# A change to a kernel

A Trainium2 kernel in raw Bass. Each change is traced through the code before it is run; then its result is given, and at the end why.

## The inputs

From the reference program:

~~~python
kernel_name = 'mk_perceiver_d1_seqx_r8_d2a0ea'
~~~

The reference program's inputs, by name, type and shape:

~~~text
x: float32 [128, 32, 128]
ctx_768: float32 [128, 257, 96]
L0_xattn_Wq: float32 [128, 1024]
L0_xattn_Wk: float32 [96, 1024]
L0_xattn_Wv: float32 [96, 1024]
L0_xattn_Wo: float32 [1024, 128]
L0_xattn_bo: float32 [128]
L0_attn_mix_k: float32 [1, 1, 128]
L0_attn_mix_v: float32 [1, 1, 128]
L0_attn_mix_r: float32 [1, 1, 128]
L0_attn_W_key: float32 [128, 128]
L0_attn_W_value: float32 [128, 128]
L0_attn_W_receptance: float32 [128, 128]
L0_attn_W_output: float32 [128, 128]
L0_attn_time_decay: float32 [16]
L0_attn_time_first: float32 [16]
L0_ffn_Wr: float32 [8, 128]
L0_ffn_br: float32 [8]
L0_ffn_W1: float32 [8, 512, 128]
L0_ffn_b1: float32 [8, 512]
L0_ffn_W2: float32 [8, 128, 512]
L0_ffn_b2: float32 [8, 128]
~~~

## The kernel

This version passes the check below. Parts that the changes do not touch are left out, as marked.

~~~python
from contextlib import ExitStack
import concourse.bass as bass
from concourse import mybir
ALU = mybir.AluOpType
ACT = mybir.ActivationFunctionType
AX = mybir.AxisListType
F32 = mybir.dt.float32
F16 = mybir.dt.float16
I32 = mybir.dt.int32
U32 = mybir.dt.uint32
P = 128
EPS = 1e-5
FMAX = 3.4028234663852886e38
def wait(eng, sem, value):
    if isinstance(value, int) and value <= 0:
        return
    eng.wait_ge(sem, value)
class Chain:
    def __init__(self, eng, sem):
        self.eng, self.sem, self.base, self.count = eng, sem, 0, 0
    def at(self, base):
        self.base, self.count = base, 0
    def link(self, ins):
        self.count += 1
        ins.then_inc(self.sem, 1)
        self.eng.wait_ge(self.sem, self.base + self.count)
    def mark(self, ins):
        self.count += 1
        ins.then_inc(self.sem, 1)
def perceiver_layer_kernel(nc, x, ctx, Wq, Wk, Wv, Wo, bo, mix_k, mix_v, mix_r, W_key, W_value,
                           W_rec, W_out, decay, first, Wr, br, W1, b1, W2, b2, out):
    B, N, C = x.shape
    _, M, CC = ctx.shape
    HD = Wq.shape[1]
    H = 16
    D = HD // H
    SCALE = float(D) ** -0.5
    TOK = B * N
    G = TOK // P
    GB = P // N
# ... lines 41 to 45 left out
    NP2 = 2
    CH = 8
    CT = G // CH
    SEQ = CT * GB
    T = CT * P
    E = Wr.shape[0]
    FF = W1.shape[1]
    FC = FF // P
# ... lines 54 to 61 left out
    def sb(name, shape, dt=F32):
        return top.enter_context(nc.sbuf_tensor(name, shape, dt))
    def sem(name):
        return top.enter_context(nc.semaphore(name))
    with top:
        bank = [top.enter_context(nc.psum_tensor(f"bank{i}", [P, 512], F32)) for i in range(8)]
        R = sb("R", [P, G, RW])
        X = R[:, :, 0:C]
        identf = sb("identf", [P, P])
        one = sb("one", [P, 1])
        ident = sb("ident", [P, P], F16)
        stats = sb("stats", [P, G, 6])
        mean = sb("mean", [P, G])
        std = sb("std", [P, G])
        rst = sb("rst", [P, G])
# ... lines 77 to 82 stand in the diff
        s_stat = sem("s_stat")
        s_var = sem("s_var")
        s_std = sem("s_std")
        s_ln = sem("s_ln")
        s_out = sem("s_out")
        s_w = sem("s_w")
        s_wT = sem("s_wT")
        s_wTc = sem("s_wTc")
        s_ab = sem("s_ab")
# ... lines 92 to 100 left out
        s_ctx = [sem(f"s_ctx{i}") for i in range(NP2)]
# ... lines 102 to 106 left out
        s_z = [sem(f"s_z{i}") for i in range(NP2)]
# ... lines 108 to 125 left out
        s_Oh = sem("s_Oh")
        s_Ol = sem("s_Ol")
        s_y = sem("s_y")
        s_res = sem("s_res")
        s_w2 = sem("s_w2")
        s_w2T = sem("s_w2T")
        s_w2Tc = sem("s_w2Tc")
        s_tab = sem("s_tab")
# ... lines 134 to 141 stand in the diff
        s_w3h = sem("s_w3h")
        s_w3l = sem("s_w3l")
        s_small = sem("s_small")
        s_smallT = sem("s_smallT")
        s_ftab = sem("s_ftab")
        s_fill = sem("s_fill")
        s_row = sem("s_row")
        s_hot = sem("s_hot")
# ... lines 150 to 154 left out
        s_f = {n: sem("f_" + n) for n in ("xn", "xT", "xc", "lg", "rt")}
        s_xs = [sem(f"s_xs{u}") for u in range(4)]
        s_store = [sem(f"s_store{u}") for u in range(4)]
        s_t = {n: sem("t_" + n) for n in ("xn", "xT", "xh", "xl", "h", "hr", "hh", "hl", "y", "yb", "out")}
# ... lines 159 to 188 left out
        Tl = asb("Tl", [P, NP2, MC, Q], F16)
        L12 = asb("L12", [LR, NP2, P], F16)
        Oh = asb("Oh", [CC, NP2, H, P], F16)
        Ol = asb("Ol", [CC, NP2, H, P], F16)
        warena = ExitStack()
        wq_r = warena.enter_context(nc.sbuf_tensor("wq_r", [P, HD], F32))
        wk_r = warena.enter_context(nc.sbuf_tensor("wk_r", [CC, HD], F32))
        wv_r = warena.enter_context(nc.sbuf_tensor("wv_r", [CC, HD], F32))
        wo_r = warena.enter_context(nc.sbuf_tensor("wo_r", [P, H // 2, C], F32))
        wqT = warena.enter_context(nc.sbuf_tensor("wqT", [P, H // 2, P], F32))
        wkT = warena.enter_context(nc.sbuf_tensor("wkT", [P, H // 2, CC], F32))
        wvT = warena.enter_context(nc.sbuf_tensor("wvT", [P, H // 2, CC], F32))
        warena.close()
        arena.close()
# ... lines 203 to 235 stand in the diff
        W1h = lsb("W1h", [P, E, FF], F16)
        W1l = lsb("W1l", [P, E, FF], F16)
        W2h = lsb("W2h", [P, E, FF], F16)
        W2l = lsb("W2l", [P, E, FF], F16)
        wrr = lsb("wrr", [E, C])
        wrT = lsb("wrT", [P, E])
        brb = lsb("brb", [P, E])
        b1r = lsb("b1r", [E * FC, P])
        b1T = lsb("b1T", [P, E * FC])
        b2b = lsb("b2b", [P, E, C + 1])
        desc = lsb("desc", [P, E])
# ... lines 247 to 259 left out
        run = lsb("run", [P, G, E])
        before = lsb("before", [P, G, E])
# ... lines 262 to 351 left out
        def exists(n, last=B):
            return not isinstance(n, int) or 0 <= n < last
# ... lines 354 to 386 left out
        def act_step(it, j):
# ... lines 388 to 393 left out
            for t in range(QT):
                if exists(n + 1):
# ... lines 396 to 398 left out
                    nc.scalar.activation(Pe[:, n_par(j + 1), t, :], bank[SB[t]][:, 0:M], ACT.Exp,
                                         bias=nmax[:, n_par(j + 1), t:t + 1],
# ... lines 401 to 403 left out
            if exists(n - 1):
# ... lines 405 to 407 left out
                nc.scalar.activation(Oh[:, ((j - 1) // GB) % NP2, :, ((j - 1) % GB) * N:((j - 1) % GB + 1) * N],
                                     bank[6][0:CC, :].rearrange("p (h t) -> p h t", h=H), ACT.Copy).then_inc(s_Oh, 1)
        def q_view(buf, par, c):
            return buf[:, par, :, c * P:(c + 1) * P].rearrange("p b (h t) -> p h b t", h=QT)
        def act_q(k, par, c):
            wait(nc.scalar, s_q, k + 1)
            wait(nc.scalar, s_S, QT * (k - c) - QT * GB)
            nc.scalar.activation(q_view(qh, par, c), bank[3][0:CC, :].rearrange("p (h b t) -> p h b t", h=QT, b=GB),
                                 ACT.Copy).then_inc(s_qh, 1)
        def dve_q(k, par, c):
            wait(nc.vector, s_qh, k + 1)
            nc.vector.tensor_tensor(q_view(ql, par, c), bank[3][0:CC, :].rearrange("p (h b t) -> p h b t", h=QT, b=GB),
                                    q_view(qh, par, c), ALU.subtract).then_inc(s_ql, 1)
        def dve_step(it, j):
# ... lines 422 to 424 left out
            for kind, t in (("max", 0), ("max", 1), ("low", 0), ("max", 2), ("low", 1), ("max", 3)):
                if kind == "low" and exists(n - 1):
                    wait(nc.vector, s_Th, MC * (n - 1) + t + 1)
                    nc.vector.tensor_tensor(Tl[:, n_par(j - 1), t, :], bank[4 + t][:, :], Th[:, n_par(j - 1), t, :],
                                            ALU.subtract).then_inc(s_Tl, 1)
# ... lines 430 to 435 left out
            if exists(n + 1):
                wait(nc.vector, s_exp, QT * (n + 2))
                wait(nc.vector, s_pn, n)
                nc.vector.reciprocal(rsum[:, n_par(j + 1), :], sums[:, n_par(j + 1), :]).then_inc(s_rs, 1)
# ... lines 440 to 443 left out
            if exists(n - 1):
                wait(nc.vector, s_Oh, n)
                sl = (slice(None), ((j - 1) // GB) % NP2, slice(None), slice(((j - 1) % GB) * N, ((j - 1) % GB + 1) * N))
                nc.vector.tensor_tensor(Ol[sl], bank[6][0:CC, :].rearrange("p (h t) -> p h t", h=H), Oh[sl],
                                        ALU.subtract).then_inc(s_Ol, 1)
            if jj == 1 and exists(g - 1, G):
                wait(nc.vector, s_y, g)
                tile = X[:, bass.ds(g - 1, 1), :].rearrange("p o c -> p (o c)")
                nc.vector.tensor_tensor(tile, tile, bank[3][:, 0:C], ALU.add).then_inc(s_res, 1)
# ... lines 453 to 464 left out
        def pool_step(it, j):
            n, g, jj, gp = where(it, j)
            if exists(n + 1):
                wait(nc.gpsimd, s_rs, n + 2)
                wait(nc.gpsimd, s_T, MC * n)
                par = n_par(j + 1)
# ... lines 471 to 476 left out
                nc.gpsimd.tensor_tensor(e12[:, par, 0:R3:2, :], lastcol.unsqueeze(1).broadcast_to([P, 2, QT]),
                                        one[:, 0:1].unsqueeze(2).broadcast_to([P, 2, QT]), ALU.mult).then_inc(s_ehi, 1)
                wait(nc.gpsimd, s_ehi, n + 2)
                nc.gpsimd.tensor_tensor(e12[:, par, 1, :], lastcol, e12[:, par, 0, :], ALU.subtract).then_inc(s_elo, 1)
            if exists(n + 4):
                if (j + 4) % GB == 0:
                    wait(nc.gpsimd, s_ctx[((j + 4) // GB) % NP2], 32 * (it + 1 + ((j + 4) // GB - ((j + 4) // GB) % NP2) // NP2))
                pool_prep(n + 4, (j + 4) % NC8, ((j + 4) // GB) % NP2, (j + 4) % GB)
        def pipeline(eng, step):
            for j in range(-1, 7):
                step(0, j)
            with eng.Fori(1, B // 8 - 1) as it:
                for j in range(-1, 7):
                    step(it, j)
            for j in range(-1, 10):
                step(B // 8 - 1, j)
        def over_chunks(eng):
            def run(body):
                body(0)
# ... lines 496 to 501 stand in the diff
            with eng.Fori(3, NT // UN) as it:
                for u in range(-3, UN - 3):
                    step(it, u)
            for u in range(UN - 3, UN + 3):
                step(NT // UN - 1, u)
        LS = G + 6 + 5
        def dve_stats(chain, base):
            @over_chunks(nc.vector)
            def _(i):
                for t in range(CT):
                    nc.vector.bn_stats(stats[:, bass.ds(CT * i + t, 1), :].rearrange("p o s -> p (o s)"),
                                       X[:, bass.ds(CT * i + t, 1), :].rearrange("p o c -> p (o c)"))\
                        .then_inc(chain.sem, 1)
            chain.at(base + G)
            nc.vector.wait_ge(chain.sem, base + G)
# ... lines 517 to 522 left out
        def dve_rstd(chain, phase):
            nc.vector.tensor_tensor(varp[:, :], varp[:, :], tmpv[:, :], ALU.add).then_inc(s_var, 1)
# ... lines 525 to 534 left out
        def dve_norm(i, par, s):
            for t in range(CT):
                k = CT * i + t
                last = nc.vector.tensor_scalar(xn[:, par, t, :], X[:, bass.ds(k, 1), :].rearrange("p o c -> p (o c)"),
                                               mean[:, bass.ds(k, 1)],
                                               rst[:, bass.ds(k, 1)], ALU.subtract, ALU.mult)
            last.then_inc(s, 1)
        def pe_norm_T(par, b, s):
            for t in range(CT):
                last = nc.tensor.transpose(bank[b][:, t * P:(t + 1) * P], xn[:, par, t, :], identf[:, :])
            last.then_inc(s, 1)
        @block.sync
        def _(sp):
            sp.dma_start(X[:, :, :], xt_dram).then_inc(s_x, 16)
            sp.dma_start(wq_r[:, :], Wq).then_inc(s_w, 16)
            sp.dma_start(wk_r[:, :], Wk).then_inc(s_w, 16)
            sp.dma_start(wv_r[:, :], Wv).then_inc(s_w, 16)
            sp.dma_start(wo_r[:, :, :], Wo.rearrange("(a p) c -> p a c", p=P)).then_inc(s_w, 16)
            sp.dma_start(bob[:, :], bo.rearrange("(o c) -> o c", o=1).broadcast_to([P, C])).then_inc(s_bo, 16)
            sp.dma_start(c256[:, :], ctx[:, LAST, :]).then_inc(s_c256, 16)
            sp.wait_ge(s_raw0, 2)
            def load_ctx(g, par):
                b0 = GB * g
                wait(sp, s_clo, GB * (g - 1))
                sp.dma_start(raw[:, par, :, 0:MC, :], ctx_main[:, bass.ds(b0, GB), :, :]).then_inc(s_ctx[par], 16)
                sp.dma_start(raw[0:1, par, :, MC, :], ctx[bass.ds(b0, GB), LAST:M, :].rearrange("b o c -> o b c"))\
                    .then_inc(s_ctx[par], 16)
            def load_z(g, par):
                wait(sp, s_PV, GB * (g - 1))
                for t in range(QT):
                    sp.dma_start(Z[t:LR:QT, par, :, t, :], zdram[:, bass.ds(GB * g, GB), :]).then_inc(s_z[par], 16)
            load_ctx(0, 0)
            load_ctx(1, 1)
            sp.wait_ge(s_ch, 2)
            for r, part in enumerate((c256h, c256h, c256l)):
                sp.dma_start(zdram[r], part[:, :]).then_inc(s_zd, 16)
# ... lines 571 to 581 stand in the diff
                sp.dma_start(mix[:, i:i + 1], col(m)).then_inc(s_w2, 16)
# ... lines 583 to 588 stand in the diff
            sp.dma_start(b2b[:, :, 0:C], b2.rearrange("(o e) d -> o e d", o=1).broadcast_to([P, E, C])).then_inc(s_w3, 16)
            sp.wait_ge(s_ftab, 8)
            sp.dma_start(sorted_rows.rearrange("(t p) c -> p t c", p=P),
                         fill[:, :].unsqueeze(1).broadcast_to([P, NT, RW])).then_inc(s_fill, 16)
            @over_chunks(sp)
            def _(i):
                wait(sp, s_w3T, 2 * i)
                sp.dma_start(w1r[:, :, :], W1[bass.ds(i, 1)].rearrange("e (f p) d -> p (e f) d", p=P)).then_inc(s_w3r, 16)
                sp.dma_start(w2fr[:, :], W2[bass.ds(i, 1)].rearrange("e d f -> d (e f)")).then_inc(s_w3r, 16)
            sp.wait_ge(s_sorted, 16 * G)
            def load_tile(s, u):
                wait(sp, s_t["xn"], s - UN + 1)
                wait(sp, s_t["yb"], s - UN + 1)
                sp.dma_start(xs[:, u, :], sorted_rows[bass.ds(P * s, P), :]).then_inc(s_xs[u], 16)
# ... lines 603 to 607 left out
            for u in range(UN):
                sp.wait_ge(s_store[u], 16 * (NT // UN))
        @block.gpsimd
        def _(pool):
            nc.gpsimd.memset(identf[:, :], 0.0).then_inc(s_id, 1)
# ... lines 613 to 616 left out
            nc.gpsimd.affine_select(out=identf[:, :], in_=identf[:, :], compare_op=ALU.not_equal, fill=1.0,
                                    base=0, pattern=[[-1, P]], channel_multiplier=1).then_inc(s_const, 1)
            pool.wait_ge(s_const, 1)
            nc.gpsimd.tensor_copy(ident[:, :], identf[:, :]).then_inc(s_const, 1)
            pool.wait_ge(s_const, 2)
            pool.wait_ge(s_c256, 16)
            nc.gpsimd.tensor_copy(c256h[:, :], c256[:, :]).then_inc(s_ch, 1)
            pool.wait_ge(s_ch, 1)
            nc.gpsimd.tensor_tensor(c256l[:, :], c256[:, :], c256h[:, :], ALU.subtract).then_inc(s_ch, 1)
            pool.wait_ge(s_ctx[0], 32)
            for b in range(GB - 1):
                pool_prep(b, b, 0, b)
            pool.wait_ge(s_bo, 16)
# ... lines 630 to 652 stand in the diff
            nc.gpsimd.memset(b2b[:, :, C:C + 1], 0.0).then_inc(s_ftab, 1)
            nc.gpsimd.memset(fill[:, :], 0.0).then_inc(s_ftab, 1)
            nc.gpsimd.iota(kk[:, :, :], pattern=[[0, E], [P, G]], base=0, channel_multiplier=0,
                           allow_small_or_imprecise_dtypes=True).then_inc(s_ftab, 1)
            nc.gpsimd.iota(ti[:, :, :], pattern=[[1, NT], [0, E]], base=0, channel_multiplier=0,
                           allow_small_or_imprecise_dtypes=True).then_inc(s_ftab, 1)
            pool.wait_ge(s_ftab, 7)
            nc.gpsimd.iota(fill[:, C:C + 1], pattern=[[1, 1]], base=FAR, channel_multiplier=1,
                           allow_small_or_imprecise_dtypes=True).then_inc(s_ftab, 1)
            nc.gpsimd.iota(R[:, :, C], pattern=[[P, G]], base=0, channel_multiplier=1,
                           allow_small_or_imprecise_dtypes=True).then_inc(s_ftab, 1)
# ... lines 664 to 682 stand in the diff
            pool.wait_ge(s_te, 1)
            for g in range(G):
                nc.gpsimd.indirect_dma_start(sorted_rows, bass.IndirectOffsetOnAxis(ap=pos[:, g:g + 1], axis=0),
                                             R[:, g, :], None, bounds_check=NT * P - 1).then_inc(s_sorted, 16)
            def pool_tile(it, u):
                s = UN * it + u
                if exists(s - 3, NT):
                    wait(pool, s_t["out"], s - 2)
                if exists(s + 1, NT):
                    w = (u + 1) % UN
                    e = pool.value_load(tei[0:1, bass.ds(s + 1, 1)], min_val=0, max_val=E - 1)
                    wait(pool, s_xs[w], 16 * (it + 1 + (u + 1) // UN))
                    pool.wait_ge(s_w3, 32)
                    nc.gpsimd.tensor_tensor(yb[:, w, :], xs[:, w, 0:C + 1],
# ... lines 697 to 705 left out
        def _(act):
            act_std(1)
            for k in range(6):
                act.wait_ge(s_wT, k + 1)
                dst, w = ((wqT, P), (wkT, CC), (wvT, CC))[k // 2]
# ... lines 711 to 713 left out
            for k in range(8):
                act.wait_ge(s_ab, k + 1)
                if k < 4:
                    nc.scalar.activation(heads(Ahi, k),
                                         bank[2 + k % 2][:, 0:4 * CC].rearrange("p (a c) -> p a c", a=4), ACT.Copy,
                                         scale=SCALE).then_inc(s_abh, 1)
# ... lines 720 to 724 left out
            def _(i):
                act.wait_ge(s_x1T, i + 1)
                nc.scalar.activation(x1h[:, bass.ds(T * i, T)], bank[4][:, :], ACT.Copy).then_inc(s_x1h, 1)
            for c in range(QT):
                act_q(c, 0, c)
            pipeline(nc.scalar, act_step)
            act_std(2)
            act.wait_ge(s_smallT, 1)
            nc.scalar.activation(wrT[:, :], bank[0][:, 0:E], ACT.Copy).then_inc(s_smallT, 1)
            nc.scalar.activation(b1T[:, :], bank[0][:, E:E + E * FC], ACT.Copy).then_inc(s_smallT, 1)
            act.wait_ge(s_w2T, 1)
            nc.scalar.activation(w2T[:, :, :].rearrange("p a c -> p (a c)"), bank[1][:, :], ACT.Copy).then_inc(s_w2Tc, 1)
            act.wait_ge(s_w2, 16 * (7 + 2 * HS))
            nc.scalar.activation(nlw[:, :], dcy[:, :], ACT.Exp).then_inc(s_texp, 1)
            act.wait_ge(s_tdve, 1)
# ... lines 740 to 760 stand in the diff
                wait(act, s_f["rt"], i - 1)
                nc.scalar.activation(x3T[:, i % 2, :], bank[4 * (i % 2)][:, :], ACT.Copy).then_inc(s_f["xc"], 1)
            act.wait_ge(s_te, 1)
            act.wait_ge(s_f["lg"], CH)
            def act_tile(it, u):
                s = UN * it + u
                if exists(s, NT):
                    v = u % 2
                    e = act.value_load(tei[0:1, bass.ds(s, 1)], min_val=0, max_val=E - 1)
# ... lines 770 to 772 left out
                    for f in range(FC):
                        last = nc.scalar.activation(hr[:, v, f, :], bank[2 + v][:, f * P:(f + 1) * P], ACT.Relu,
                                                    bias=b1T[:, bass.ds(FC * e + f, 1)])
                    last.then_inc(s_t["hr"], 1)
                if exists(s + 2, NT):
                    wait(act, s_t["h"], s + 1)
                    wait(act, s_t["xT"], s + 3)
                    nc.scalar.activation(xsh[:, u % 2, :], bank[u % 2][:, 0:P], ACT.Copy).then_inc(s_t["xh"], 1)
                if exists(s, NT):
                    wait(act, s_t["y"], s - 3)
                    wait(act, s_t["hr"], s + 1)
                    nc.scalar.activation(hh[:, u % UN, :, :], hr[:, u % 2, :, :], ACT.Copy).then_inc(s_t["hh"], 1)
            over_tiles(act, act_tile)
        @block.tensor
        def _(pe):
# ... lines 788 to 798 left out
            for k in range(8):
                wait(pe, s_abl, k - 1)
                for a in range(4):
                    lo, pair = (k % 2) * D, (k % 4) // 2 * 4 + a
# ... lines 803 to 810 left out
            def _(i):
                pe.wait_ge(s_xn1, i + 1)
                wait(pe, s_x1l, i)
                pe_norm_T(0, 4, s_x1T)
            pe.wait_ge(s_x1l, CH)
            pe.wait_ge(s_abl, 8)
            pe_ctxT(0, 0, 0)
            for c in range(QT):
                pe_q(c, c, slice(0, P))
            pe.wait_ge(s_ql, QT)
            pipeline(nc.tensor, pe_step)
            pe.wait_ge(s_res, G)
            pe.wait_ge(s_w2, 16 * (7 + 2 * HS))
            for a in range(4):
                last = nc.tensor.transpose(bank[1][:, a * P:(a + 1) * P], w2r[:, a, :], identf[:, :])
            last.then_inc(s_w2T, 1)
            pe.wait_ge(s_small, 32)
            nc.tensor.transpose(bank[0][:, 0:E], wrr[:, :], identf[0:E, 0:E])
# ... lines 829 to 861 stand in the diff
                    wait(pe, s_f["xc"], i - 1)
                    pe_norm_T(i % 2, 4 * (i % 2), s_f["xT"])
                if i:
                    k = i - 1
                    pe.wait_ge(s_f["xc"], k + 1)
                    wait(pe, s_f["lg"], k - 1)
                    for t in range(CT):
                        last = nc.tensor.matmul(bank[1 + 4 * (k % 2)][:, t * E:(t + 1) * E],
# ... lines 870 to 872 left out
            for k, m in enumerate((tri, onesh)):
# ... lines 874 to 881 left out
            def pe_tile(it, u):
                s = UN * it + u
                v = u % 2
                if exists(s, NT):
# ... lines 886 to 888 left out
                    pe.wait_ge(s_w3l, 2 * E)
# ... lines 890 to 895 left out
                if exists(s + 2, NT):
                    wait(pe, s_t["xn"], s + 3)
                    wait(pe, s_t["xl"], s + 1)
                    nc.tensor.transpose(bank[v][:, 0:P], xsn[:, v, :], identf[:, :]).then_inc(s_t["xT"], 1)
                if exists(s - 2, NT):
# ... lines 901 to 904 left out
                    pe.wait_ge(s_w3l, 2 * E)
# ... lines 906 to 913 left out
        def _(dve):
# ... lines 915 to 918 left out
            for k in range(8):
                dve.wait_ge(s_abh, k + 1)
                if k < 4:
                    nc.vector.scalar_tensor_tensor(heads(Alo, k), bank[2 + k % 2][:, 0:4 * CC].rearrange("p (a c) -> p a c", a=4),
                                                   SCALE, heads(Ahi, k), ALU.mult, ALU.subtract).then_inc(s_abl, 1)
                else:
                    nc.vector.tensor_tensor(heads(Blo, k - 4), bank[2 + k % 2][0:CC, :].rearrange("p (a c) -> p a c", a=4),
                                            heads(Bhi, k - 4), ALU.subtract).then_inc(s_abl, 1)
            @over_chunks(dve)
            def _(i):
                wait(dve, s_x1T, i)
                dve_norm(i, 0, s_xn1)
                dve.wait_ge(s_x1h, i + 1)
                nc.vector.tensor_tensor(x1l[:, bass.ds(T * i, T)], bank[4][:, :], x1h[:, bass.ds(T * i, T)],
                                        ALU.subtract).then_inc(s_x1l, 1)
# ... lines 934 to 937 left out
            pipeline(nc.vector, dve_step)
            dve.wait_ge(s_res, G)
            base = LS
            dve_stats(chain, base)
            dve_rstd(chain, 2)
            dve.wait_ge(s_w2, 16 * (7 + 2 * HS))
            chain.link(nc.vector.tensor_scalar(omm[:, :], mix[:, :], -1.0, 1.0, ALU.mult, ALU.add))
            dve.wait_ge(s_texp, 1)
# ... lines 946 to 1002 stand in the diff
            nc.vector.tensor_copy(R[:, :, C + 1], mean[:, :]).then_inc(s_row, 1)
            nc.vector.tensor_copy(R[:, :, C + 2], rst[:, :]).then_inc(s_row, 1)
            dve.wait_ge(s_w3, 32)
            dve_norm(0, 0, s_f["xn"])
            for i in range(CH):
                if i + 1 < CH:
                    wait(dve, s_f["xT"], i)
                    dve_norm(i + 1, (i + 1) % 2, s_f["xn"])
                dve.wait_ge(s_f["rt"], i + 1)
                nc.vector.tensor_tensor(lg[:, CT * i:CT * (i + 1), :],
                                        bank[1 + 4 * (i % 2)][:, 0:CT * E].rearrange("p (t e) -> p t e", e=E),
                                        brb[:, :].unsqueeze(1).broadcast_to([P, CT, E]), ALU.add)\
                    .then_inc(s_f["lg"], 1)
            dve.wait_ge(s_f["lg"], CH)
# ... lines 1017 to 1029 left out
            dve.wait_ge(s_route, r.count)
# ... lines 1031 to 1048 left out
            def dve_tile(it, u):
# ... lines 1050 to 1056 left out
                if exists(s + 3, NT):
                    v, w = (u + 1) % 2, (u + 3) % UN
                    wait(dve, s_xs[w], 16 * (it + 1 + (u + 3) // UN))
                    wait(dve, s_t["xT"], s + 2)
                    nc.vector.tensor_scalar(xsn[:, v, :], xs[:, w, 0:C], xs[:, w, C + 1:C + 2], xs[:, w, C + 2:C + 3],
                                            ALU.subtract, ALU.mult).then_inc(s_t["xn"], 1)
# ... lines 1063 to 1067 left out
                if exists(s - 2, NT):
                    v, w = u % 2, (u - 2) % UN
                    wait(dve, s_t["yb"], s - 1)
                    wait(dve, s_store[w], 16 * (it + (u - 2) // UN))
# ... lines 1072 to 1098 left out
~~~

## The check

Each version is built for the chip and then run in the instruction-level simulator with its race detector on. The run must end, and the outputs must be finite and agree with the reference within bounds. A version can fail by a data race, a semaphore race, a deadlock, NaN or inf, wrong values, a read of memory that it has not written, or a refusal by the build. The simulator fills memory that was never written with NaN and refuses most reads of bytes that still belong to an earlier tile.

## Change 1, to the kernel above

~~~diff
--- before.py
+++ after.py
@@ -77,6 +77,20 @@
         tmpv = sb("tmpv", [P, G])
         varp = sb("varp", [P, G])
         xn = sb("xn", [P, 2, CT, C])
+        w2r = sb("w2r", [P, 4, C])
+        w2T = sb("w2T", [P, 4, C])
+        w2a = sb("w2a", [P, 3, C])
+        w2b = sb("w2b", [P, 3, C])
+        mix = sb("mix", [P, 3])
+        omm = sb("omm", [P, 3])
+        dcy = sb("dcy", [P, 2])
+        nlw = sb("nlw", [P, 2])
+        nlw2 = sb("nlw2", [P, 2])
+        tt = sb("tt", [P, N + 1])
+        apw = sb("apw", [P, N + 1])
+        iap = sb("iap", [P, N + 1])
+        blk = sb("blk", [P, P])
+        onesn = sb("onesn", [P, N])
         s_id = sem("s_id")
         s_const = sem("s_const")
         s_x = sem("s_x")
@@ -134,8 +148,8 @@
         s_texp = sem("s_texp")
         s_tdve = sem("s_tdve")
         s_ln2 = sem("s_ln2")
-        s_m = {n: sem("m_" + n) for n in ("xn", "xT", "xc", "tmp", "mix", "kvr", "ek", "er", "er1", "sum",
-                                          "cs", "st", "o", "y", "res", "ch")}
+        s_m = {n: sem("m_" + n) for n in ("w", "zero", "xn", "xT", "xc", "k", "v", "r", "ek", "er", "er1", "sum", "esum",
+                                          "ekv", "fab", "cs", "st", "rec", "o", "y", "res", "ch")}
         s_w3 = sem("s_w3")
         s_w3r = sem("s_w3r")
         s_w3T = sem("s_w3T")
@@ -203,33 +217,21 @@
         late = ExitStack()
         def lsb(name, shape, dt=F32):
             return late.enter_context(nc.sbuf_tensor(name, shape, dt))
-        w2r = lsb("w2r", [P, 4, C])
-        w2T = lsb("w2T", [P, 4, C])
-        mix = lsb("mix", [P, 3])
-        omm = lsb("omm", [P, 3])
-        dcy = lsb("dcy", [P, 2])
-        nlw = lsb("nlw", [P, 2])
-        nlw2 = lsb("nlw2", [P, 2])
-        tt = lsb("tt", [P, N + 1])
-        apw = lsb("apw", [P, N + 1])
-        iap = lsb("iap", [P, N + 1])
-        blk = lsb("blk", [P, P])
-        onesn = lsb("onesn", [P, N])
-        xT33 = lsb("xT33", [P, SEQ, N + 1])
-        tmp3 = lsb("tmp3", [P, 3, T])
-        xm3 = lsb("xm3", [P, 3, T])
-        ek = lsb("ek", [P, T])
-        er = lsb("er", [P, T])
-        dmx = lsb("dmx", [P, T])
-        ekv = lsb("ekv", [P, T])
+        xT33 = lsb("xT33", [P, 2, SEQ, N + 1])
+        ek = lsb("ek", [P, 2, T])
+        er = lsb("er", [P, 2, T])
+        er1 = lsb("er1", [P, 2, T])
+        esum = lsb("esum", [P, 2, T])
+        ekv = lsb("ekv", [P, 2, T])
         fab = lsb("fab", [P, 2, T])
         cs = lsb("cs", [P, 2, SEQ, N + 1])
         sraw = lsb("sraw", [P, 2, T])
         scl = lsb("scl", [P, 2, T])
         sst = lsb("sst", [P, 2, T])
-        num = lsb("num", [P, T])
+        num = lsb("num", [P, 2, T])
         den = lsb("den", [P, T])
-        rec = lsb("rec", [P, T])
+        den1 = lsb("den1", [P, T])
+        rec = lsb("rec", [P, 2, T])
         oT = lsb("oT", [P, T])
         w1r = lsb("w1r", [P, FC, C])
         w2fr = lsb("w2fr", [P, FF])
@@ -496,6 +498,20 @@
                 with eng.Fori(1, CH) as i:
                     body(i)
             return run
+        def time(a):
+            return a.rearrange("p (s n) -> p s n", n=N)
+        def over_seqs(a):
+            return a.unsqueeze(1).broadcast_to([P, SEQ, N])
+        def over_pairs(step):
+            def run(eng):
+                for u in range(-2, 2):
+                    step(0, u)
+                with eng.Fori(1, CH // 2 - 1) as it:
+                    for u in range(2):
+                        step(it, u)
+                for u in range(4):
+                    step(CH // 2 - 1, u)
+            return run
         def over_tiles(eng, step):
             for u in range(-3, 2 * UN + 1):
                 step(0, u)
@@ -571,11 +587,6 @@
             sp.wait_ge(s_zd, 16 * R3)
             load_z(0, 0)
             load_z(1, 1)
-            with sp.Fori(1, G // 2) as i:
-                for par in range(NP2):
-                    load_ctx(2 * i + par, par)
-                    load_z(2 * i + par, par)
-            sp.wait_ge(s_res, G)
             for i, w in enumerate((W_key, W_value, W_rec, W_out)):
                 sp.dma_start(w2r[:, i, :], w).then_inc(s_w2, 16)
             for i, m in enumerate((mix_k, mix_v, mix_r)):
@@ -583,6 +594,11 @@
             for i, v in enumerate((decay, first)):
                 for a in range(HS):
                     sp.dma_start(dcy[a:P:HS, i:i + 1], v.rearrange("(h o) -> h o", o=1)).then_inc(s_w2, 16)
+            with sp.Fori(1, G // 2) as i:
+                for par in range(NP2):
+                    load_ctx(2 * i + par, par)
+                    load_z(2 * i + par, par)
+            sp.wait_ge(s_res, G)
             sp.dma_start(wrr[:, :], Wr).then_inc(s_small, 16)
             sp.dma_start(b1r[:, :], b1.rearrange("e (f p) -> (e f) p", p=P)).then_inc(s_small, 16)
             sp.dma_start(brb[:, :], br.rearrange("(o e) -> o e", o=1).broadcast_to([P, E])).then_inc(s_w3, 16)
@@ -630,23 +646,23 @@
             pool.wait_ge(s_xn1, CH)
             nc.gpsimd.tensor_tensor(X[:, :, :], X[:, :, :], bob[:, :].unsqueeze(1).broadcast_to([P, G, C]), ALU.add)\
                 .then_inc(s_bo, 1)
-            pipeline(nc.gpsimd, pool_step)
-            pool.wait_ge(s_res, G)
             nc.gpsimd.iota(tt[:, :], pattern=[[1, N + 1]], base=0, channel_multiplier=0,
                            allow_small_or_imprecise_dtypes=True).then_inc(s_tab, 1)
-            nc.gpsimd.iota(desc[:, :], pattern=[[-1, E]], base=E, channel_multiplier=0,
-                           allow_small_or_imprecise_dtypes=True).then_inc(s_tab, 1)
-            nc.gpsimd.memset(xT33[:, :, :], 0.0).then_inc(s_tab, 1)
-            nc.gpsimd.memset(cs[:, :, :, :], 0.0).then_inc(s_tab, 1)
             nc.gpsimd.memset(onesn[:, :], 1.0).then_inc(s_tab, 1)
             nc.gpsimd.memset(blk[:, :], 1.0).then_inc(s_tab, 1)
-            pool.wait_ge(s_tab, 6)
+            pool.wait_ge(s_tab, 3)
             bv = blk[:, :].rearrange("p (h a) -> p h a", a=HS)
             nc.gpsimd.affine_select(out=bv, in_=bv, compare_op=ALU.is_ge, fill=0.0, base=0,
                                     pattern=[[-HS, H], [0, HS]], channel_multiplier=1).then_inc(s_tab, 1)
-            pool.wait_ge(s_tab, 7)
+            pool.wait_ge(s_tab, 4)
             nc.gpsimd.affine_select(out=bv, in_=bv, compare_op=ALU.is_ge, fill=0.0, base=HS - 1,
                                     pattern=[[HS, H], [0, HS]], channel_multiplier=-1).then_inc(s_tab, 1)
+            pipeline(nc.gpsimd, pool_step)
+            pool.wait_ge(s_res, G)
+            nc.gpsimd.memset(xT33[:, :, :, 0:1], 0.0).then_inc(s_m["zero"], 1)
+            nc.gpsimd.memset(cs[:, :, :, 0:1], 0.0).then_inc(s_m["zero"], 1)
+            nc.gpsimd.iota(desc[:, :], pattern=[[-1, E]], base=E, channel_multiplier=0,
+                           allow_small_or_imprecise_dtypes=True).then_inc(s_m["zero"], 1)
             nc.gpsimd.memset(tri[:, :], 1.0).then_inc(s_ftab, 1)
             nc.gpsimd.memset(onesh[:, :], 1.0).then_inc(s_ftab, 1)
             nc.gpsimd.memset(onesr[:, :], 1.0).then_inc(s_ftab, 1)
@@ -664,19 +680,28 @@
             pool.wait_ge(s_ftab, 9)
             nc.gpsimd.affine_select(out=tri[:, :], in_=tri[:, :], compare_op=ALU.is_gt, fill=0.0, base=0,
                                     pattern=[[1, P]], channel_multiplier=-1).then_inc(s_ftab, 1)
-            @over_chunks(nc.gpsimd)
-            def _(i):
-                pool.wait_ge(s_tdve, 1)
-                pool.wait_ge(s_m["xc"], i + 1)
-                for k in range(3):
-                    last = nc.gpsimd.tensor_tensor(tmp3[:, k, :].rearrange("p (s n) -> p s n", n=N), xT33[:, :, 0:N],
-                                                   omm[:, k:k + 1].unsqueeze(2).broadcast_to([P, SEQ, N]), ALU.mult)
-                last.then_inc(s_m["tmp"], 1)
-                for k in range(2):
-                    pool.wait_ge(s_m["cs"], 2 * i + k + 1)
-                    nc.gpsimd.tensor_tensor(sraw[:, k, :].rearrange("p (s n) -> p s n", n=N), cs[:, k, :, 0:N],
-                                            apw[:, 0:N].unsqueeze(1).broadcast_to([P, SEQ, N]), ALU.mult)\
-                        .then_inc(s_m["st"], 1)
+            def pool_mix(it, u):
+                s, p = 2 * it + u, u % 2
+                if exists(s, CH):
+                    for k in range(2):
+                        wait(pool, s_m["ch"], 7 * (s - 1) + k + 3)
+                        wait(pool, s_m["cs"], 2 * s + k + 1)
+                        nc.gpsimd.tensor_tensor(time(sraw[:, k, :]), cs[:, k, :, 0:N], over_seqs(apw[:, 0:N]), ALU.mult)\
+                            .then_inc(s_m["st"], 1)
+                if exists(s + 1, CH):
+                    q = 1 - p
+                    wait(pool, s_m["cs"], 2 * s + 2)
+                    wait(pool, s_m["ekv"], s + 2)
+                    nc.gpsimd.tensor_tensor(time(fab[:, 0, :]), time(ekv[:, q, :]), over_seqs(iap[:, 1:N + 1]), ALU.mult)\
+                        .then_inc(s_m["fab"], 1)
+                    wait(pool, s_m["esum"], s + 2)
+                    nc.gpsimd.tensor_tensor(time(fab[:, 1, :]), time(esum[:, q, :]), over_seqs(iap[:, 1:N + 1]), ALU.mult)\
+                        .then_inc(s_m["fab"], 1)
+                if exists(s, CH):
+                    wait(pool, s_m["y"], s)
+                    wait(pool, s_m["rec"], s + 1)
+                    nc.gpsimd.tensor_tensor(oT[:, :], num[:, p, :], rec[:, p, :], ALU.mult).then_inc(s_m["o"], 1)
+            over_pairs(pool_mix)(pool)
             pool.wait_ge(s_fill, 16)
             pool.wait_ge(s_row, 2)
             pool.wait_ge(s_pos, 1)
@@ -740,21 +765,35 @@
             act.wait_ge(s_tab, 1)
             nc.scalar.activation(apw[:, :], tt[:, :], ACT.Exp, scale=nlw2[:, 0:1])\
                 .then_inc(s_texp, 1)
-            @over_chunks(act)
-            def _(i):
-                act.wait_ge(s_m["xT"], i + 1)
-                wait(act, s_m["mix"], i)
-                nc.scalar.activation(xT33[:, :, 1:N + 1], bank[0][:, :].rearrange("p (s n) -> p s n", n=N), ACT.Copy)\
-                    .then_inc(s_m["xc"], 1)
-                act.wait_ge(s_m["kvr"], 3 * i + 1)
-                wait(act, s_m["res"], i)
-                nc.scalar.activation(ek[:, :], bank[1][:, :], ACT.Exp).then_inc(s_m["ek"], 1)
-                act.wait_ge(s_m["kvr"], 3 * i + 3)
-                nc.scalar.activation(er[:, :], bank[3][:, :], ACT.Exp, scale=-1.0).then_inc(s_m["er"], 1)
-                for k, dst in enumerate((W1h, W2h)):
-                    act.wait_ge(s_w3T, 2 * i + k + 1)
-                    nc.scalar.activation(dst[:, bass.ds(i, 1), :].rearrange("p o f -> p (o f)"), bank[6 + k][:, :],
-                                         ACT.Copy).then_inc(s_w3h, 1)
+            act.wait_ge(s_m["zero"], 1)
+            def act_mix(it, u):
+                s, p = 2 * it + u, u % 2
+                if exists(s + 1, CH):
+                    q = 1 - p
+                    wait(act, s_m["fab"], 2 * s)
+                    wait(act, s_m["rec"], s)
+                    wait(act, s_m["sum"], s + 2)
+                    nc.scalar.activation(esum[:, q, :], bank[4][:, :], ACT.Copy).then_inc(s_m["esum"], 1)
+                    wait(act, s_m["er1"], s)
+                    wait(act, s_m["r"], s + 2)
+                    nc.scalar.activation(er[:, q, :], bank[3][:, :], ACT.Exp, scale=-1.0).then_inc(s_m["er"], 1)
+                if exists(s + 2, CH):
+                    wait(act, s_m["r"], s + 1)
+                    wait(act, s_m["xT"], s + 3)
+                    nc.scalar.activation(xT33[:, p, :, 1:N + 1], time(bank[0][:, :]), ACT.Copy).then_inc(s_m["xc"], 1)
+                if exists(s + 1, CH):
+                    wait(act, s_m["er"], s + 2)
+                    nc.scalar.activation(er1[:, q, :], er[:, q, :], ACT.Copy, bias=1.0).then_inc(s_m["er1"], 1)
+                if exists(s + 2, CH):
+                    wait(act, s_m["ekv"], s + 1)
+                    wait(act, s_m["k"], s + 3)
+                    nc.scalar.activation(ek[:, p, :], bank[1][:, :], ACT.Exp).then_inc(s_m["ek"], 1)
+                if exists(s, CH):
+                    for k, dst in enumerate((W1h, W2h)):
+                        wait(act, s_w3T, 2 * s + k + 1)
+                        nc.scalar.activation(dst[:, bass.ds(s, 1), :].rearrange("p o f -> p (o f)"), bank[6 + k][:, :],
+                                             ACT.Copy).then_inc(s_w3h, 1)
+            over_pairs(act_mix)(act)
             act_std(3)
             for i in range(CH):
                 act.wait_ge(s_f["xT"], i + 1)
@@ -829,33 +868,45 @@
             nc.tensor.transpose(bank[0][:, E:E + E * FC], b1r[:, :], identf[0:E * FC, 0:E * FC]).then_inc(s_smallT, 1)
             pe.wait_ge(s_w2Tc, 1)
             pe.wait_ge(s_smallT, 3)
-            pe.wait_ge(s_tab, 8)
-            @over_chunks(pe)
-            def _(i):
-                pe.wait_ge(s_m["xn"], i + 1)
-                pe_norm_T(0, 0, s_m["xT"])
-                for k in range(3):
-                    pe.wait_ge(s_m["mix"], i + 1)
-                    nc.tensor.matmul(bank[1 + k][:, :], w2T[:, k, :], xm3[:, k, :], start=True, stop=True)\
-                        .then_inc(s_m["kvr"], 1)
-                pe.wait_ge(s_m["ek"], i + 1)
-                nc.tensor.matmul(bank[4][:, :], blk[:, :], ek[:, :], start=True, stop=True).then_inc(s_m["sum"], 1)
-                pe.wait_ge(s_m["o"], i + 1)
-                for t in range(CT):
-                    last = nc.tensor.matmul(bank[5][:, t * P:(t + 1) * P], oT[:, t * P:(t + 1) * P], w2T[:, 3, :],
-                                            start=True, stop=True)
-                last.then_inc(s_m["y"], 1)
-                pe.wait_ge(s_w3r, 32 * (i + 1))
-                wait(pe, s_w3l, 2 * i)
-                for f in range(FC):
-                    last = nc.tensor.transpose(bank[6][:, f * P:(f + 1) * P],
-                                               w1r[:, f, :], identf[:, :])
-                last.then_inc(s_w3T, 1)
-                for f in range(FC):
-                    last = nc.tensor.transpose(bank[7][:, f * P:(f + 1) * P],
-                                               w2fr[:, f * P:(f + 1) * P],
-                                               identf[:, :])
-                last.then_inc(s_w3T, 1)
+            pe.wait_ge(s_tab, 5)
+            pe.wait_ge(s_m["w"], 6)
+            def mix_product(k, b, p, s):
+                for w, lo, first in ((w2a, 1, True), (w2b, 0, False)):
+                    last = nc.tensor.matmul(bank[b][:, :], w[:, k, :], xT33[:, p, :, lo:lo + N], start=first, stop=not first)
+                last.then_inc(s, 1)
+            def pe_mix(it, u):
+                s, p = 2 * it + u, u % 2
+                if exists(s + 2, CH):
+                    wait(pe, s_m["xc"], s + 2)
+                    wait(pe, s_m["xn"], s + 3)
+                    pe_norm_T(p, 0, s_m["xT"])
+                if exists(s + 1, CH):
+                    wait(pe, s_m["er"], s + 1)
+                    mix_product(2, 3, 1 - p, s_m["r"])
+                if exists(s + 2, CH):
+                    wait(pe, s_m["ek"], s + 2)
+                    wait(pe, s_m["xc"], s + 3)
+                    mix_product(0, 1, p, s_m["k"])
+                    wait(pe, s_m["ekv"], s + 2)
+                    mix_product(1, 2, p, s_m["v"])
+                    wait(pe, s_m["esum"], s + 2)
+                    wait(pe, s_m["ek"], s + 3)
+                    nc.tensor.matmul(bank[4][:, :], blk[:, :], ek[:, p, :], start=True, stop=True).then_inc(s_m["sum"], 1)
+                if exists(s, CH):
+                    wait(pe, s_w3r, 32 * (s + 1))
+                    wait(pe, s_w3l, 2 * s)
+                    for k, w in enumerate((w1r[:, :, :].rearrange("p f c -> p (f c)"), w2fr)):
+                        for f in range(FC):
+                            last = nc.tensor.transpose(bank[6 + k][:, f * P:(f + 1) * P], w[:, f * P:(f + 1) * P],
+                                                       identf[:, :])
+                        last.then_inc(s_w3T, 1)
+                    wait(pe, s_m["res"], s)
+                    wait(pe, s_m["o"], s + 1)
+                    for t in range(CT):
+                        last = nc.tensor.matmul(bank[5][:, t * P:(t + 1) * P], oT[:, t * P:(t + 1) * P], w2T[:, 3, :],
+                                                start=True, stop=True)
+                    last.then_inc(s_m["y"], 1)
+            over_pairs(pe_mix)(pe)
             for i in range(CH + 1):
                 if i < CH:
                     pe.wait_ge(s_f["xn"], i + 1)
@@ -946,57 +997,62 @@
             nc.vector.tensor_scalar(nlw2[:, :], nlw[:, :], -1.0, None, ALU.mult).then_inc(s_tdve, 1)
             dve.wait_ge(s_texp, 2)
             chain.link(nc.vector.reciprocal(iap[:, :], apw[:, :]))
-            dve.wait_ge(s_tab, 8)
-            m = Chain(dve, s_m["ch"])
-            per = 12
-            @over_chunks(dve)
-            def _(i):
-                m.at(per * i)
-                dve_norm(i, 0, s_m["xn"])
-                dve.wait_ge(s_m["tmp"], i + 1)
-                for k in range(3):
-                    last = nc.vector.scalar_tensor_tensor(xm3[:, k, :].rearrange("p (s n) -> p s n", n=N),
-                                                          xT33[:, :, 1:N + 1], mix[:, k:k + 1],
-                                                          tmp3[:, k, :].rearrange("p (s n) -> p s n", n=N),
-                                                          ALU.mult, ALU.add)
-                last.then_inc(s_m["mix"], 1)
-                v3 = lambda a: a.rearrange("p (s n) -> p s n", n=N)
-                inv = iap[:, 1:N + 1].unsqueeze(1).broadcast_to([P, SEQ, N])
-                dve.wait_ge(s_m["ek"], i + 1)
-                dve.wait_ge(s_m["kvr"], 3 * i + 2)
-                m.link(nc.vector.tensor_tensor(ekv[:, :], ek[:, :], bank[2][:, :], ALU.mult))
-                m.mark(nc.vector.tensor_tensor(v3(fab[:, 0, :]), v3(ekv[:, :]), inv, ALU.mult))
-                dve.wait_ge(s_m["sum"], i + 1)
-                m.link(nc.vector.tensor_tensor(v3(fab[:, 1, :]), v3(bank[4][:, :]), inv, ALU.mult))
-                wait(dve, s_m["st"], 2 * i)
-                for k in range(2):
-                    for s in range(SEQ):
-                        last = nc.vector.tensor_tensor_scan(cs[:, k, s, 1:N + 1], onesn[:, :],
-                                                            fab[:, k, s * N:(s + 1) * N], 0.0, ALU.mult, ALU.add)
-                    last.then_inc(s_m["cs"], 1)
-                for k in range(2):
-                    dve.wait_ge(s_m["st"], 2 * i + k + 1)
-                    m.link(nc.vector.tensor_scalar(scl[:, k, :], sraw[:, k, :], -FMAX, FMAX, ALU.max, ALU.min))
-                    m.link(nc.vector.scalar_tensor_tensor(sst[:, k, :], sraw[:, k, :], FMAX, scl[:, k, :],
-                                                          ALU.is_le, ALU.mult))
-                m.mark(nc.vector.scalar_tensor_tensor(num[:, :], ekv[:, :], nlw[:, 1:2], sst[:, 0, :], ALU.mult, ALU.add))
-                m.link(nc.vector.scalar_tensor_tensor(den[:, :], bank[4][:, :], nlw[:, 1:2], sst[:, 1, :],
-                                                      ALU.mult, ALU.add))
-                m.link(nc.vector.tensor_scalar(dmx[:, :], den[:, :], 1e-6, None, ALU.max))
-                dve.wait_ge(s_m["er"], i + 1)
-                m.link(nc.vector.scalar_tensor_tensor(rec[:, :], er[:, :], 1.0, dmx[:, :], ALU.add, ALU.mult))
-                m.link(nc.vector.reciprocal(den[:, :], rec[:, :]))
-                nc.vector.tensor_tensor(oT[:, :], num[:, :], den[:, :], ALU.mult).then_inc(s_m["o"], 1)
-                assert m.count == per
-                dve.wait_ge(s_m["y"], i + 1)
-                xc = X[:, bass.ds(CT * i, CT), :]
-                nc.vector.tensor_tensor(xc, xc, bank[5][:, :].rearrange("p (t c) -> p t c", t=CT), ALU.add)\
-                    .then_inc(s_m["res"], 1)
-                for k, (hi, lo) in enumerate(((W1h, W1l), (W2h, W2l))):
-                    dve.wait_ge(s_w3h, 2 * i + k + 1)
-                    e = (slice(None), bass.ds(i, 1), slice(None))
-                    nc.vector.tensor_tensor(lo[e].rearrange("p o f -> p (o f)"), bank[6 + k][:, :],
-                                            hi[e].rearrange("p o f -> p (o f)"), ALU.subtract).then_inc(s_w3l, 1)
+            dve.wait_ge(s_w2Tc, 1)
+            for k in range(3):
+                nc.vector.tensor_scalar(w2a[:, k, :], w2T[:, k, :], mix[:, k:k + 1], None, ALU.mult).then_inc(s_m["w"], 1)
+                nc.vector.tensor_scalar(w2b[:, k, :], w2T[:, k, :], omm[:, k:k + 1], None, ALU.mult).then_inc(s_m["w"], 1)
+            dve.wait_ge(s_m["zero"], 3)
+            def dve_mix(it, u):
+                s, p = 2 * it + u, u % 2
+                if exists(s + 2, CH):
+                    wait(dve, s_m["xT"], s + 1)
+                    dve_norm(s + 2, p, s_m["xn"])
+                if exists(s + 1, CH):
+                    q = 1 - p
+                    wait(dve, s_m["o"], s)
+                    wait(dve, s_m["ek"], s + 2)
+                    wait(dve, s_m["v"], s + 2)
+                    nc.vector.tensor_tensor(ekv[:, q, :], ek[:, q, :], bank[2][:, :], ALU.mult).then_inc(s_m["ekv"], 1)
+                if exists(s - 1, CH):
+                    wait(dve, s_m["y"], s)
+                    xc = X[:, bass.ds(CT * (s - 1), CT), :]
+                    nc.vector.tensor_tensor(xc, xc, bank[5][:, :].rearrange("p (t c) -> p t c", t=CT), ALU.add)\
+                        .then_inc(s_m["res"], 1)
+                if exists(s, CH):
+                    ch = lambda n: wait(dve, s_m["ch"], 7 * s + n)
+                    for k in range(2):
+                        wait(dve, s_m["st"], 2 * s + k + 1)
+                        nc.vector.tensor_scalar(scl[:, k, :], sraw[:, k, :], -FMAX, FMAX, ALU.max, ALU.min)\
+                            .then_inc(s_m["ch"], 1)
+                    for k in range(2):
+                        ch(1 + k)
+                        nc.vector.scalar_tensor_tensor(sst[:, k, :], sraw[:, k, :], FMAX, scl[:, k, :],
+                                                       ALU.is_le, ALU.mult).then_inc(s_m["ch"], 1)
+                    ch(4)
+                    nc.vector.scalar_tensor_tensor(den[:, :], esum[:, p, :], nlw[:, 1:2], sst[:, 1, :], ALU.mult, ALU.add)\
+                        .then_inc(s_m["ch"], 1)
+                    nc.vector.scalar_tensor_tensor(num[:, p, :], ekv[:, p, :], nlw[:, 1:2], sst[:, 0, :], ALU.mult, ALU.add)\
+                        .then_inc(s_m["ch"], 1)
+                    wait(dve, s_m["er1"], s + 1)
+                    ch(5)
+                    nc.vector.scalar_tensor_tensor(den1[:, :], den[:, :], 1e-6, er1[:, p, :], ALU.max, ALU.mult)\
+                        .then_inc(s_m["ch"], 1)
+                    ch(7)
+                    nc.vector.reciprocal(rec[:, p, :], den1[:, :]).then_inc(s_m["rec"], 1)
+                    for k, (hi, lo) in enumerate(((W1h, W1l), (W2h, W2l))):
+                        wait(dve, s_w3h, 2 * s + k + 1)
+                        e = (slice(None), bass.ds(s, 1), slice(None))
+                        nc.vector.tensor_tensor(lo[e].rearrange("p o f -> p (o f)"), bank[6 + k][:, :],
+                                                hi[e].rearrange("p o f -> p (o f)"), ALU.subtract).then_inc(s_w3l, 1)
+                if exists(s + 1, CH):
+                    for k in range(2):
+                        wait(dve, s_m["st"], 2 * s + k + 1)
+                        wait(dve, s_m["fab"], 2 * s + k + 3)
+                        for b in range(SEQ):
+                            last = nc.vector.tensor_tensor_scan(cs[:, k, b, 1:N + 1], onesn[:, :],
+                                                                fab[:, k, b * N:(b + 1) * N], 0.0, ALU.mult, ALU.add)
+                        last.then_inc(s_m["cs"], 1)
+            over_pairs(dve_mix)(dve)
             dve.wait_ge(s_m["res"], CH)
             dve_stats(chain, base + LS + 2)
             dve_rstd(chain, 3)
~~~

### Trace

1. Diff in order.
 - w2r, w2T, mix, omm, dcy, nlw, nlw2, tt, apw, iap, blk, onesn move from `late` to `top`; w2a and w2b are new.
 - s_m loses tmp, mix and kvr, and gains w, zero, k, v, r, esum, ekv, fab, rec.
 - xT33, ek, er, er1, esum, ekv, num, rec get two slots; xm3, tmp3, dmx go; den1 is new.
 - over_pairs and its helpers are added.
 - sync: s_w2 loads move ahead of the ctx loop.
 - pool: tt/onesn/blk tables move before `pipeline`, s_tab ends at 5, zero counts 3, pool_mix is new.
 - act_mix, pe_mix and dve_mix replace the chunk loops, over banks 0-7.

2. Sizes. `bank[6]` split by H=16 gives N=32; then GB=4, T=512, CT=4, G=32, SEQ=16. The `top` growth is about 8.2 KiB per partition. The new mix buffers in `late` come to about 58 KiB and the four W tensors to 32 KiB. The full total cannot be formed, because allocations are left out. What is printed stands well under 208 KiB.

3. Trips. over_pairs gives s=-2..1, then it=1,2 gives s=2..5, then s=6..9. For symbolic `it`, `exists` is always true: s+2 is at most 7 and s-1 at least 1, so every index is valid. Parity u%2 equals s%2, with u=-1 giving 1.

4. Are the moved tables written before use? tt is the first s_tab increment, and act waits 1. blk needs both affine_selects, counts 4 and 5; PE waits 5. DVE no longer waits on s_tab for onesn. However, pool waited `s_tab, 3` before its zero increments, and DVE waits zero 3. desc is the third zero increment, so that wait covers it too. The w2 loads target `top` memory, which no attention buffer overlays, and their count of 4+3+2*HS matches `7 + 2 * HS`.

5. w2a/w2b: DVE waits `s_w2Tc, 1`, and omm was linked by the chain. Six increments match PE's `s_m["w"], 6`. Arithmetic: w2T has input channels on partitions, so scaling by mix and omm per partition equals mixing x. lo=1 selects the current token with mix, lo=0 the previous with omm. The start/stop pair forms one group per whole bank. The moving view is 16x32 = 512 elements against 512 output columns, with dim 0 the partitions. Does column 0 of xT33 hold zeros? act waits zero 1, and PE waits xc, so yes.

6. First trips for deadlock.
 - s=-2: DVE norms tile 0; PE transposes it; act copies xT33[0], xc=1; PE issues k and v; act makes ek=1; PE issues sum=1.
 - s=-1: DVE norms tile 1, then ekv 0 (ek>=1, v>=1 hold). PE transposes tile 1, then r 0. act does esum 0, er 0, xc=2, er1 0; PE issues k 1; act makes ek=2. PE v 1 waits ekv>=1, which is met. Pool makes fab=2, and the DVE scans give cs=2.
 - s=0: PE does r 1, k 2, v 2 (ekv>=2), sum 2 (esum>=2, ek>=3), weight transposes, then o>=1. Pool makes st=2, fab=4, then needs rec>=1. DVE reaches rec from st>=2 and er1>=1. After that DVE needs w3h, which act gives after w3T, and PE issued w3T before its o wait. No cycle.

7. Middle trip s=3. PE: xc>=5, xn>=6; er>=4; ek>=5; ekv>=5; esum>=5. act esum for tile 4: fab>=6, rec>=3, sum>=5. DVE ekv for tile 4: o>=3, ek>=5, v>=5, all from the previous step or earlier in this one. Scan for tile 4: st>=7,8 and fab>=9,10; pool issues those after cs>=8, which DVE gave at the end of s=2. Closed.

8. Last trips. At s=7 PE skips its first three blocks and needs o>=8, res>=7; the latter comes from DVE at s=7 after y>=7. At s=8 DVE adds tile 7 on y>=8. `s_m["ch"]` ends at 56, seven per tile. Nothing waits above a produced count.

9. Is every two-slot buffer free when rewritten?
 - xT33[p]: act waits r>=s+1, and PE's r of tile s follows its k and v; the TensorE page of the Trainium skill says matmuls complete in program order.
 - ek[p]: ekv>=s+1, and sum>=s+2 was taken in act's first block.
 - er[q]: er1>=s. er1[q] and esum[q]: rec>=s, with esum's pool reader closed by fab>=2s.
 - ekv[q]: o>=s. This follows rec, hence num, and pool's earlier fab product on the same partitions and cores.
 - num and rec slots: also o>=s, from tile s-1, beyond the tile s-2 needed.

10. Single buffers. fab is rewritten after cs>=2s+2. cs is rewritten after st>=2s+k+1. sraw[k] waits `7 * (s - 1) + k + 3`: for k=0 that is sst0, count 3; for k=1 it is sst1, count 4. oT waits y>=s. Inside DVE, ch(1+k), ch(4), ch(5) and ch(7) cover scl, sst, den and den1. The VectorE page of the Trainium skill names a semaphore among the cures for stale same-engine reads after writes.

11. Does DVE read esum[p] without a wait on esum? Its scan for that tile waited fab>=2s+2, and pool's second fab product waited on esum. Ordered. Pool's iap and apw reads lie behind ekv and cs, increments DVE makes after its texp wait and iap link.

12. PSUM: bank0 by xc, bank1 by ek, bank2 by ekv, bank3 by er, bank4 by esum, bank5 by res, banks 6/7 by w3l, each at the previous tile's count. esum replaces the DVE reads of bank4. In phase 3, PE's xn waits follow DVE's `res, CH`, so banks 1, 4 and 5 are drained. Closed.

13. Operands: pool touches only SBUF. `ACT.Copy` with bias=1.0 gives er+1 by the documented affine form. `max(den,1e-6)*er1` is the old product. The chain still has two links (omm, iap), so `base + LS + 2` holds.

14. No fault was found. The riskiest new access is the rewrite of ekv[q] while pool and DVE may still read it; `wait(dve, s_m["o"], s)` closes it. Leftover risks are unprinted allocation space and the builder's view of the 3-D moving operand. The forecast is a pass.

Verdict before the run: it passes the check (chance of passing: 85 in 100).

### Result

The version passed the check.

## Why change 1 passed

A near version failed with a data race:

~~~text
RaceCondition: Single-core race (core 0)
READ(ek) without proper synchronization with prior op WRITE(ek) which is Activation instruction #1055, but this READ is only synchronized with Activation instructions through #1054.
Prior Instruction I-1946 : ACT Activation wait:S[m_k]>=1 out=[dt.float32@ek_set:[[1024, 128], [1, 512]]] in=[dt.float32@bank1_set:[[512, 128], [1, 512]], 0, 1, 0] func=ActivationFunctionType.Exp  update:S[m_ek]++1
Current Instruction I-8172 : DVE TensorTensor wait:S[m_v]>=1 out=[dt.float32@ekv_set:[[1024, 128], [1, 512]]] in=[dt.float32@ek_set:[[1024, 128], [1, 512]], dt.float32@bank2_set:[[512, 128], [1, 512]]] op=AluOpType.mult  update:S[m_ekv]++1
~~~

From that version to this one:

~~~diff
--- before.py
+++ after.py
@@ -1011,4 +1011,5 @@
                     q = 1 - p
                     wait(dve, s_m["o"], s)
+                    wait(dve, s_m["ek"], s + 2)
                     wait(dve, s_m["v"], s + 2)
                     nc.vector.tensor_tensor(ekv[:, q, :], ek[:, q, :], bank[2][:, :], ALU.mult).then_inc(s_m["ekv"], 1)
~~~

The fragile place is the DVE product `nc.vector.tensor_tensor(ekv[:, q, :], ek[:, q, :], bank[2][:, :], ALU.mult)`. It needs two producers: ACT's `Exp` into `ek` and PE's v product in bank 2.

The v count does not imply the ek count. For tile s+2, PE waits `s_m["ek"], s + 2`, which is only the previous tile's exponential, then issues k and v. It asks for `s_m["ek"], s + 3` only afterwards, before the sum matmul. So v can reach its count while ACT is still writing that tile's `ek`. At u=-1, s=-1: DVE needs `ek` of tile 0, v>=1 is met, and PE's ek wait before k 0 was for 0, which `wait` drops. `wait(dve, s_m["ek"], s + 2)` asks for 1 and orders the read.

The near version lacks exactly that line. Its message names the pair: ACT I-1946, `Exp` from bank 1 with `update:S[m_ek]++1`, against DVE I-8172, which carries `wait:S[m_v]>=1` and is synchronized only through Activation instruction #1054, one short of #1055.

The deciding rule is the message's: a read must be synchronized with the write it consumes. The code supplies the counts.

On a chip. No chip run of this version is shown, and a pass in the simulator leaves that open.

The trace in hindsight. The forecast was right. Step 6 took the deciding count, "ekv 0 (ek>=1, v>=1 hold)", and step 7 repeated it as "o>=3, ek>=5, v>=5". Neither said that v alone leaves `ek` open, and step 14 named a different access, the rewrite of `ekv[q]`, as riskiest.

One figure is approximate: step 2's "about 8.2 KiB". With C=128 and N=32 the bare sizes of the moved and new `top` tensors sum to 8252 bytes, 8.06 KiB. Nothing rested on it.

The pass settles step 14's two doubts for the build and the simulator: allocation space, and the 3-D moving operand. Step 2 rested on left-out allocations.

To carry over. When a software-pipelined loop gives an operation two inputs from different engines, check a wait for each. One producer's semaphore covers the other if its engine waited for at least that same tile's count before issuing, directly or through a chain of waits; here PE had not before v.
